# Graph attention layers followed by a top-two mixture of experts

A Trainium2 kernel in raw Bass, and a series of changes to it. Each change is traced through the code, then its result is given.

The kernel normalises and projects 1250 nodes, sorts 20000 edges into 50 groups of 512 slots, and turns them into a dense count matrix by one-hot matmuls, then runs three layers of four attention heads and a routed expert stage. During counting the vector block builds one-hot columns, the tensor block multiplies them into PSUM banks 0 to 5 (three banks per group, alternating) and interleaves the projection `h_half` into banks 6 and 7. The activation block copies counts to `cnt` with `count_store` and projected rows to DRAM with `h_store`, and the vector block adds `cnt` into `CT`. The sync block issues the weight and row loads. All of it is ordered by explicit semaphores: `s_oh` and `s_ohu` for the one-hots, `s_cev` and `s_ct` for the counts, `s_h` and `s_he` for the projection, `s_wa` and `s_aB` for the logit weights.

## The inputs

The reference program's inputs, by name, type and shape:

~~~text
x: float32 [1250, 768]
src: int32 [20000]
dst: int32 [20000]
edge_weight1: float32 [20000, 1]
L0_gnn_W_ah: float32 [768, 768]
L0_gnn_b_ah: float32 [768]
L0_gnn_W0: float32 [768, 768]
L0_gnn_a_src0: float32 [4, 192]
L0_gnn_a_dst0: float32 [4, 192]
L0_gnn_b0: float32 [768]
L0_gnn_W1: float32 [768, 768]
L0_gnn_a_src1: float32 [4, 192]
L0_gnn_a_dst1: float32 [4, 192]
L0_gnn_b1: float32 [768]
L0_gnn_W2: float32 [768, 768]
L0_gnn_a_src2: float32 [4, 192]
L0_gnn_a_dst2: float32 [4, 192]
L0_gnn_b2: float32 [768]
L0_gnn_W_out: float32 [2304, 768]
L0_gnn_b_out: float32 [768]
L0_ffn_Wg: float32 [768, 8]
L0_ffn_W1: float32 [8, 768, 512]
L0_ffn_W2: float32 [8, 256, 768]
~~~

## The kernel

This version passes the check below. Parts that the changes do not touch are left out, as marked.

~~~python
from contextlib import ExitStack
import concourse.bass as bass
from concourse import mybir
F32 = mybir.dt.float32
F16 = mybir.dt.float16
BF16 = mybir.dt.bfloat16
I32 = mybir.dt.int32
U32 = mybir.dt.uint32
I16 = mybir.dt.int16
ALU = mybir.AluOpType
ACT = mybir.ActivationFunctionType
AX = mybir.AxisListType
ds = bass.ds
N = 1250
T = 125
NT = N // T
D = 768
P = 128
KT = D // P
LAYERS = 3
HEADS = 4
C = D // HEADS
CP = C + 1
HEADS_ALL = LAYERS * HEADS
PAIRS = HEADS_ALL // 2
SLOPE = 0.2
LN_EPS = 1e-5
BIG = 1.0e30
E = 20000
ET = E // T
GROUP = 4
SLOTS = GROUP * P
NG = (E + NT * (SLOTS - 1)) // SLOTS
NG += NG % 2
ST = NG * GROUP
CHUNK = 417
CW = 3 * CHUNK
CHUNKS = [(0, CHUNK), (CHUNK, CHUNK), (2 * CHUNK, N - 2 * CHUNK)]
EXPERTS = 8
TOPK = 2
HID = 256
CAP = int(1.2 * N / EXPERTS)
RT = 3
ROWS = RT * T
assert TOPK * CAP < ROWS and NG * SLOTS >= E + NT * (SLOTS - 1) - SLOTS
def gnn_moe(nc, x, src, dst, W_ah, b_ah, Wl, a_src, a_dst, bl, W_out, b_out, Wg, W1, W2, out):
    h_dram = nc.dram_tensor("h_rows", (HEADS_ALL, N, C), F32, kind="Internal").ap()
    logit_rows = nc.dram_tensor("logit_rows", (2 * HEADS_ALL, N), F32, kind="Internal").ap()
    uv_rows = nc.dram_tensor("uv_rows", (2 * HEADS_ALL, N), F32, kind="Internal").ap()
    emb_dram = nc.dram_tensor("emb_t", (LAYERS * D, N), F32, kind="Internal").ap()
    y_dram = nc.dram_tensor("y_rows", (N + 1, D), F32, kind="Internal").ap()
    ye_dram = nc.dram_tensor("expert_rows", (EXPERTS * ROWS, D), F32, kind="Internal").ap()
    with ExitStack() as ctx:
        ctx.enter_context(nc.allow_non_contiguous_dma("bias columns and node tiles"))
        def sem(name):
            return ctx.enter_context(nc.semaphore(name))
        def alloc(stack):
            return lambda name, shape, dt: stack.enter_context(nc.sbuf_tensor(name, shape, dt))
        sb = alloc(ctx)
        PS = ctx.enter_context(nc.psum_tensor("PS", [P, 8, 512], F32))
        PSB = PS[:, :, :].rearrange("p b c -> p (b c)").bitcast(BF16).rearrange("p (b c) -> p b c", b=8)
# ... lines 62 to 66 left out
        CT = sb("CT", [T, 3 * NT, CHUNK], I16)
# ... lines 68 to 94 left out
        region("region_a",
               [("x1T", [P, KT, N], F32), ("W0", [P, KT, D], F32), ("W1", [P, KT, D], F32)],
               [("emb", [T, NT, 2 * C], F32), ("embT", [P, 3, N], F32), ("hs1", [T, NT, CP], F32),
                ("uB1", [P, N], F32), ("vB1", [P, N], F32)],
               [("x2", [T, NT, D], F32), ("EB0", [P, LAYERS * KT, T], F32), ("EB1", [P, LAYERS * KT, T], F32),
                ("y0", [T, D], F32), ("y1", [T, D], F32), ("boB", [P, D], F32), ("xr0", [T, D], F32),
                ("rr0", [T, D // 2], F32), ("rr1", [T, D // 2], F32), ("zrow", [1, D // 2], F32)],
               [("x2_", [T, NT, D], F32), ("g0_0", [T, D], F32), ("g0_1", [T, D], F32), ("g0_2", [T, D], F32),
                ("g1_0", [T, D], F32), ("g1_1", [T, D], F32), ("g1_2", [T, D], F32)])
        region("region_b",
               [("X", [T, NT, D], F32), ("xnT", [P, KT, N], F32)],
               [("vB0", [P, N], F32), ("neg_or_w", ([("NEG", [T, NT, N], BF16)], [("Wt", [P, KT, D], F32), ("cnt0", [T, 3, CHUNK], I16), ("cnt1", [T, 3, CHUNK], I16)])), ("asB0", [P, N], F32), ("asB1", [P, N], F32),
                ("junk0", [T, N], BF16), ("junk1", [T, N], BF16), ("maskb0", [T, N], BF16), ("maskb1", [T, N], BF16),
                ("Lr", [2 * HEADS_ALL, N], F32), ("UVr", [2 * HEADS, N], F32)],
               [("vB0_", [P, N], F32), ("Wo", [P, LAYERS * KT, D], F32)],
               [("W1s1", [P, KT, 2 * HID], F32), ("W2s1", [P, 2, D], F32), ("XgT0", [P, KT, ROWS], F32),
                ("XgT1", [P, KT, ROWS], F32), ("Xg0", [T, D], F32), ("Xg1", [T, D], F32), ("Xg2", [T, D], F32)])
        hsb = [sb(f"hsb{i}", [T, D // 2], F32) for i in range(4)]
        mx_all = sb("mx_all", [T, NT, HEADS_ALL], F32)
        logitc = sb("logitc", [T, NT, 2 * HEADS_ALL], F32)
        UV = [sb(f"UV{i}", [T, NT, 2 * HEADS], F32) for i in range(2)]
        zz = sb("zz", [T, NT, HEADS], F32)
        region("region_c",
               [("aB", [P, 2, D], F32), ("wa", [P, KT, 2 * HEADS_ALL], F32), ("wjunk", [P, 2, C], F32),
                ("one_row", [T, ET], F16), ("local1", [T, ET], F32), ("other1", [T, ET], F32), ("slot1", [T, ET], F32),
                ("tile1", [T, ET], F32), ("cols", [T, 8, NT], F32), ("gbF", [1, NG], F32), ("gbI", [1, NG], I32),
                ("sorted", [P, 2 * ST], F32),
                ("sort_or_count",
                 ([("xn0", [T, D], F32), ("xn1", [T, D], F32), ("sumx", [T, NT], F32), ("nmean", [T, NT], F32),
                   ("sumsq", [T, NT], F32), ("ve", [T, NT], F32), ("mhalf", [T, NT], F32), ("rstd", [T, NT], F32),
                   ("sjunk", [T, D], BF16), ("srcI", [T, ET], I32), ("dstI", [T, ET], I32), ("key", [T, ET], F32),
                   ("bucket", [T, ET], F32), ("inb", [T, NT, ET], F16), ("cum", [T, NT, ET], F16),
                   ("tot16", [T, NT], F16), ("colsI", [T, 2, NT], I32), ("tmpj", [T, ET], F32), ("pos", [T, ET], F32),
                   ("posI", [T, 3, ET], I32)]
                  + [(f"pick{i}", [T, 2, P], F16) for i in range(4)] + [(f"put{i}", [T, ST], F16) for i in range(4)],
                  [(f"oh_src{i}", [P, T], F16) for i in range(2 * GROUP)]
                  + [(f"oh_dst{i}", [P, CW], F16) for i in range(2 * GROUP)]))],
               [("tt0", [T, N], F32), ("tt1", [T, N], F32), ("ex0", [T, N], F32), ("ex1", [T, N], F32),
                ("pr0", [T, N], F32), ("pr1", [T, N], F32), ("hs0", [T, NT, CP], F32), ("uB0", [P, N], F32),
                ("den", [T, NT], F32), ("rs", [T, NT], F32)],
               [("W1s0", [P, KT, 2 * HID], F32), ("W2s0", [P, 2, D], F32), ("sg0", [P, ROWS], F32), ("sg1", [P, ROWS], F32),
                ("actT", [P, 2, ROWS], F32), ("ye0", [T, D], F32), ("ye1", [T, D], F32), ("xr1", [T, D], F32),
                ("yT0", [P, KT, T], F32), ("yT1", [P, KT, T], F32),
                ("WgS", [P, KT, EXPERTS], F32), ("st2", [T, 12], F32), ("mv2", [T, 4], F32),
                ("rstd2", [T, NT], F32), ("mh2", [T, 1], F32), ("lg", [T, NT, EXPERTS], F32), ("top", [T, NT, 8], F32),
                ("tidx", [T, NT, 8], U32), ("idxF", [T, NT, TOPK], F32), ("oh2", [T, NT, TOPK * EXPERTS], F16),
                ("ohp", [T, NT, TOPK * EXPERTS], F32), ("posk", [T, NT, TOPK], F32), ("keep", [T, NT, TOPK], F32),
                ("rk", [T, NT, TOPK], F32), ("rsub", [T, NT, TOPK], F32), ("rtile", [T, NT, TOPK], F32),
                ("rslot", [T, NT, TOPK], F32), ("tmpk", [T, NT, TOPK], F32), ("rowF", [T, NT, TOPK], F32),
                ("ohs0", [T, T], F16), ("ohs1", [T, T], F16), ("oht0", [T, EXPERTS * RT], F16),
                ("oht1", [T, EXPERTS * RT], F16), ("edt", [T, NT], F32)])
        Wt, cnt = tensors["Wt"], [tensors["cnt0"], tensors["cnt1"]]
        x1T, xnT, X, NEG, Lr, Wo, emb, embT = (tensors[k] for k in ("x1T", "xnT", "X", "NEG", "Lr", "Wo", "emb", "embT"))
        W, asB, junk, maskb, hs, uB, vB, tt, ex, pr, xn = (
            [tensors[f"{k}{i}"] for i in range(2)]
            for k in ("W", "asB", "junk", "maskb", "hs", "uB", "vB", "tt", "ex", "pr", "xn"))
        pick, put = ([tensors[f"{k}{i}"] for i in range(4)] for k in ("pick", "put"))
        oh_src, oh_dst = ([tensors[f"{k}{i}"] for i in range(2 * GROUP)] for k in ("oh_src", "oh_dst"))
        (aB, wa, wjunk, sumx, nmean, sumsq, ve, mhalf, rstd, sjunk, srcI, dstI, key, other1, bucket, local1, inb, cum,
         one_row, tot16, cols, colsI, tmpj, pos, posI, slot1, tile1, gbF, gbI, sorted_, UVr, den, rs) = (
            tensors[k] for k in ("aB", "wa", "wjunk", "sumx", "nmean", "sumsq", "ve", "mhalf", "rstd", "sjunk", "srcI",
                                 "dstI", "key", "other1", "bucket", "local1", "inb", "cum", "one_row", "tot16", "cols",
                                 "colsI", "tmpj", "pos", "posI", "slot1", "tile1", "gbF", "gbI", "sorted", "UVr", "den",
                                 "rs"))
        rowI = sb("rowI", [T, NT * TOPK], I32)
        tokI = sb("tokI", [T, EXPERTS * RT], I32)
        wk = sb("wk", [T, NT, TOPK], F32)
        x2, boB, zrow, WgS, st2, mv2, rstd2, mh2, lg, top, tidx, idxF, oh2, ohp, posk, keep, rk, rsub, rtile = (
            tensors[k] for k in ("x2", "boB", "zrow", "WgS", "st2", "mv2", "rstd2", "mh2", "lg", "top", "tidx", "idxF",
                                 "oh2", "ohp", "posk", "keep", "rk", "rsub", "rtile"))
        rslot, tmpk, rowF, edt, actT = (tensors[k] for k in ("rslot", "tmpk", "rowF", "edt", "actT"))
        EB, xr, rr, y, yT, ohs, oht, W1s, W2s, XgT, sg, ye = (
            [tensors[f"{k}{i}"] for i in range(2)]
            for k in ("EB", "xr", "rr", "y", "yT", "ohs", "oht", "W1s", "W2s", "XgT", "sg", "ye"))
        g0, g1 = ([tensors[f"{k}{i}"] for i in range(3)] for k in ("g0_", "g1_"))
        Xg = [tensors[f"Xg{i}"] for i in range(3)]
        def sems(name, n):
            return [sem(f"{name}{i}") for i in range(n)]
        s_x = sems("x_tile", NT)
        s_wah, s_small, s_edges, s_aB, s_lrd, s_uvd, s_wo, s_misc, s_zr, s_ed = (sem(n) for n in (
            "wah_loaded", "small_loaded", "edges_loaded", "a_rows_loaded", "logit_rows_written", "uv_rows_written",
            "wout_loaded", "stage6_small_loaded", "zero_row_written", "embT_written"))
        s_w, s_asB, s_hs, s_eb, s_xr, s_yd, s_w1, s_w2, s_yed = (sems(n, 2) for n in (
            "w_loaded", "source_row_loaded", "head_loaded", "emb_tile_loaded", "residual_loaded", "y_written",
            "expert_w1_loaded", "expert_w2_loaded", "expert_rows_written"))
        s_wt = sem("w2_for_logits_loaded")
        s_hd = sems("h_written", 4)
        s_xg, s_g0, s_g1, s_od = (sems(n, 3) for n in (
            "rows_gathered", "first_rows_gathered", "second_rows_gathered", "result_written"))
        s_c, s_ctz, s_ssq, s_rstd, s_xn, s_tp, s_tpe, s_x1, s_x1e = (sem(n) for n in (
            "constants", "counts_cleared", "squares_summed", "rstd_ready", "xn_ready", "xn_transposed", "xnT_stored",
            "x1_banks", "x1T_stored"))
# ... lines 187 to 208 left out
        HALF = D // 2
        HU = LAYERS * NT * 2
        COUNT_H = NG // 2
        UNITS = HEADS_ALL * NT
        H_BEFORE_LOGITS = 1
        PERM = 9
# ... lines 215 to 217 left out
        PAIR_GROUPS = [(0, 4), (4, 8), (8, NT)]
        def row(ap):
            return ap.rearrange("(o n) -> o n", o=1)
        def half_tile(i):
            return i // (2 * NT), (i // 2) % NT, i % 2
        block = ctx.enter_context(nc.Block())
        @block.sync
        def _(sp):
            for t in range(NT):
                sp.dma_start(X[:, t, :], x[t * T:(t + 1) * T, :]).then_inc(s_x[t], 16)
            sp.dma_start(W[0][:, :, :], W_ah.rearrange("(k p) n -> p k n", p=P)).then_inc(s_wah, 16)
            sp.dma_start(b_ahT[:, :], b_ah.rearrange("(k p) -> p k", p=P)).then_inc(s_small, 16)
            for l in range(LAYERS):
                sp.dma_start(blT[:, l * KT:(l + 1) * KT],
                             bl[l].rearrange("(k p) -> p k", p=P)).then_inc(s_small, 16)
            for l in range(LAYERS):
                b = (l + 1) % 2
                if l >= 1:
                    sp.wait_ge(s_wa, l)
                for i, a in enumerate((a_src[l], a_dst[l])):
                    sp.dma_start(aB[:, i, :], row(a.rearrange("h c -> (h c)")).broadcast_to([P, D])).then_inc(s_aB, 16)
                if l == 1:
                    sp.wait_ge(s_x1, 3 * KT)
                if l == 2:
                    sp.wait_ge(s_h, 2 * NT)
                sp.dma_start(W[b][:, :, :], Wl[l].rearrange("(k p) n -> p k n", p=P)).then_inc(s_w[b], 16)
                if l == 1:
                    sp.dma_start(Wt[:, :, :], Wl[2].rearrange("(k p) n -> p k n", p=P)).then_inc(s_wt, 16)
            sp.wait_ge(s_lre, 3)
            sp.dma_start(logit_rows[:, :], Lr[:, :]).then_inc(s_lrd, 16)
            sp.wait_ge(s_lrd, 16)
            def load_row(j):
                l, h = divmod(j, HEADS)
                if j >= 2:
                    sp.wait_ge(s_mx, NT * (j - 1))
                r0 = l * 2 * HEADS + h
                sp.dma_start(asB[j % 2][:, :], logit_rows[r0:r0 + 1, :].broadcast_to([P, N])).then_inc(s_asB[j % 2], 16)
            def store_uv(l):
                sp.wait_ge(s_uvr, 3 * (l + 1))
                sp.dma_start(uv_rows[l * 2 * HEADS:(l + 1) * 2 * HEADS, :], UVr[:, :]).then_inc(s_uvd, 16)
            def load_head(head):
                l, h = divmod(head, HEADS)
                q = head % 2
                if head >= 2:
                    sp.wait_ge(s_pu, 2 + (head - 1) * NT)
                sp.wait_ge(s_uvd, 16 * (l + 1))
                sp.dma_start(hs[q][:, :, 0:C], h_dram[head].rearrange("(t p) c -> p t c", p=T)).then_inc(s_hs[q], 16)
                for k, buf in enumerate((uB, vB)):
                    r0 = l * 2 * HEADS + k * HEADS + h
                    sp.dma_start(buf[q][:, :], uv_rows[r0:r0 + 1, :].broadcast_to([P, N])).then_inc(s_hs[q], 16)
            def store_pair(pair):
                sp.wait_ge(s_te, 3 + 9 * pair + 9)
                sp.dma_start(emb_dram[pair * 3 * P:(pair + 1) * 3 * P, :].rearrange("(k p) n -> p k n", p=P),
                             embT[:, :, :]).then_inc(s_ed, 16)
# ... lines 272 to 283 left out
            load_row(2 * HEADS + 1)
            sp.wait_ge(s_h, HU)
            sp.wait_ge(s_pu, 3)
            load_head(1)
# ... lines 288 to 303 left out
            def load_expert(e):
                if e >= 2:
                    sp.wait_ge(s_h1, 4 * (e - 1))
                    sp.wait_ge(s_yb, 2 * RT * (e - 1))
                sp.dma_start(W1s[e % 2][:, :, :], W1[e].rearrange("(k p) n -> p k n", p=P)).then_inc(s_w1[e % 2], 16)
                sp.dma_start(W2s[e % 2][:, :, :], W2[e].rearrange("(k p) n -> p k n", p=P)).then_inc(s_w2[e % 2], 16)
# ... lines 310 to 337 left out
            def link(ins):
                chain[0] += 1
                ins.then_inc(s_gch, 1)
                g.wait_ge(s_gch, chain[0])
# ... lines 342 to 386 left out
        def _(pe):
# ... lines 388 to 403 left out
            for c, (c0, cn) in enumerate(CHUNKS):
                pe.wait_ge(s_tpe, 2 * -(-(c0 + cn) // T))
                for m in range(KT):
                    u = KT * c + m
                    if u >= 2:
                        pe.wait_ge(s_x1e, u - 1)
                    for k in range(KT):
                        mm = pe.matmul(PS[:, 6 + u % 2, 0:cn], W[0][:, k, m * P:(m + 1) * P], xnT[:, k, c0:c0 + cn],
                                       start=(k == 0), stop=(k == KT - 1))
                        if k == KT - 1:
                            mm.then_inc(s_x1, 1)
                        while permuted < min(ET, PERM * u + -(-PERM * (k + 1) // KT)):
                            n = permuted
                            permuted += 1
                            pe.wait_ge(s_pick, n + 1)
                            for i in range(2):
                                mp = pe.matmul(PS[:, 4 + i, 0:ST], pick[n % 4][:, i, :], put[n % 4][:, :],
                                               start=(n == 0), stop=(n == ET - 1))
                            mp.then_inc(s_perm, 1)
            def h_half(i, ks=range(KT)):
                l, t, c = half_tile(i)
                b = (l + 1) % 2
                if t == 0 and c == 0:
                    pe.wait_ge(s_w[b], 16 * (l // 2 + 1))
                if i >= 2 and 0 in ks:
                    pe.wait_ge(s_he, i - 1)
                for k in ks:
                    mm = pe.matmul(PS[0:T, 6 + i % 2, 0:HALF], x1T[:, k, t * T:(t + 1) * T],
                                   W[b][:, k, c * HALF:(c + 1) * HALF], start=(k == 0), stop=(k == KT - 1))
                    if k == KT - 1:
                        mm.then_inc(s_h, 1)
            pe.wait_ge(s_x1e, 3 * KT)
            for i in range(COUNT_H):
                for g in (2 * i, 2 * i + 1):
                    if g >= 2:
                        pe.wait_ge(s_cev, g - 1)
                    for q in range(GROUP):
                        b = g % 2 * GROUP + q
                        h_half(i, range(b, min(b + 1, KT)))
                        pe.wait_ge(s_oh, g * GROUP + q + 1)
                        for c in range(3):
                            mm = pe.matmul(PS[0:T, 3 * (g % 2) + c, 0:CHUNK], oh_src[b][:, :],
                                           oh_dst[b][:, c * CHUNK:(c + 1) * CHUNK], start=(q == 0), stop=(q == GROUP - 1))
                        mm.then_inc(s_ohu, 1)
            for i in range(COUNT_H, COUNT_H + H_BEFORE_LOGITS):
                h_half(i)
            def mask_transposes(s):
                pe.wait_ge(s_mask, s + 1)
                for half in range(2):
                    u = 2 * s + half
                    if u >= 2:
                        pe.wait_ge(s_neg, u - 1)
                    for k in range(5):
                        mm = pe.transpose(PSB[0:T, 4 + half, k * 126:k * 126 + T],
                                          maskb[s % 2][:, (5 * half + k) * T:(5 * half + k + 1) * T], identb[0:T, 0:T])
                    mm.then_inc(s_mt, 1)
            pe.wait_ge(s_cev, NG)
            pe.wait_ge(s_wa, LAYERS)
            for c, (c0, cn) in enumerate(CHUNKS):
                for k in range(KT):
                    mm = pe.matmul(PS[0:2 * HEADS_ALL, c, 0:cn], wa[:, k, :], x1T[:, k, c0:c0 + cn],
                                   start=(k == 0), stop=(k == KT - 1))
                mm.then_inc(s_lr, 1)
                for s in range(2 * c, 2 * c + 2):
                    mask_transposes(s)
            for t in range(NT):
                for k in range(KT):
                    mm = pe.matmul(PS[0:T, 3, t * 24:(t + 1) * 24], x1T[:, k, t * T:(t + 1) * T], wa[:, k, :],
                                   start=(k == 0), stop=(k == KT - 1))
            mm.then_inc(s_lc, 1)
            i = COUNT_H + H_BEFORE_LOGITS
            for s in range(6, NT):
                mask_transposes(s)
                if s % 2:
                    h_half(i)
                    i += 1
            def uv_transposes(l, b0):
                pe.wait_ge(s_uv, l + 1)
                for q, (t0, t1) in enumerate(PAIR_GROUPS):
                    for t in range(t0, t1):
                        mm = pe.transpose(PS[0:2 * HEADS, b0 + q, (t - t0) * T:(t - t0 + 1) * T], UV[l % 2][:, t, :],
                                          ident[0:T, 0:T])
                    mm.then_inc(s_uvt, 1)
            while i < 3 * HU // 4 + 3:
                h_half(i)
                i += 1
            uv_transposes(0, 0)
            while i < HU:
                h_half(i)
                i += 1
            pe.wait_ge(s_uvr, 3)
            uv_transposes(1, 0)
            pe.wait_ge(s_uvr, 6)
            def pair_transposes(pair, k):
                pe.wait_ge(s_oe, (2 * pair + 2) * NT)
                for q, (t0, t1) in enumerate(PAIR_GROUPS):
                    pe.wait_ge(s_te, 9 * pair + 3 * k + q + 1)
                    for t in range(t0, t1):
                        mm = pe.transpose(PS[:, 5 + q, (t - t0) * T:(t - t0 + 1) * T], emb[:, t, k * P:(k + 1) * P],
                                          ident[0:T, 0:T])
                    mm.then_inc(s_tr, 1)
            pe.sem_inc(s_pu, 2)
            for u in range(UNITS):
                head, st = divmod(u, NT)
# ... lines 508 to 530 left out
            def gate_transposes(t):
                pe.wait_ge(s_y, t + 1)
                for half in range(2):
                    if t >= 1:
                        pe.wait_ge(s_yte, 2 * (t - 1) + half + 1)
                    for k in range(3):
                        mm = pe.transpose(PS[:, 4 + half, k * T:(k + 1) * T],
                                          y[t % 2][:, (3 * half + k) * P:(3 * half + k + 1) * P], ident[0:T, 0:T])
                    mm.then_inc(s_yt, 1)
            def gate_logits(t):
                pe.wait_ge(s_yte, 2 * t + 2)
                if t >= 2:
                    pe.wait_ge(s_oh2, t - 1)
                for k in range(KT):
                    mm = pe.matmul(PS[0:T, 6 + t % 2, 0:EXPERTS], yT[t % 2][:, k, :], WgS[:, k, :],
                                   start=(k == 0), stop=(k == KT - 1))
                mm.then_inc(s_lg, 1)
# ... lines 548 to 575 left out
            def row_transposes(e):
                for j in range(RT):
                    u = e * RT + j
                    pe.wait_ge(s_xg[u % 3], 16 * (u // 3 + 1))
                    for half in range(2):
                        v = 2 * u + half
                        if v >= 2:
                            pe.wait_ge(s_xte, v - 1)
                        for k in range(3):
                            mm = pe.transpose(PS[:, half, k * T:(k + 1) * T],
                                              Xg[u % 3][:, (3 * half + k) * P:(3 * half + k + 1) * P], ident[0:T, 0:T])
                        mm.then_inc(s_xt, 1)
# ... lines 588 to 614 left out
        def _(act):
            chain = [0]
            def link(ins):
                chain[0] += 1
                ins.then_inc(s_ach, 1)
                act.wait_ge(s_ach, chain[0])
            for t in range(NT):
                act.wait_ge(s_x[t], 16)
                link(act.activation(sjunk[:, :], X[:, t, :], ACT.Copy, accum_out=sumx[:, t:t + 1]))
                link(act.activation(nmean[:, t:t + 1], sumx[:, t:t + 1], ACT.Copy, scale=-1.0 / D))
                act.activation(sjunk[:, :], X[:, t, :], ACT.Square, bias=nmean[:, t:t + 1],
                               accum_out=sumsq[:, t:t + 1]).then_inc(s_ssq, 1)
                act.wait_ge(s_ssq, t + 1)
            for u in range(2 * NT):
                t, half = divmod(u, 2)
                act.wait_ge(s_tp, u + 1)
                act.activation(xnT[:, 3 * half:3 * half + 3, t * T:(t + 1) * T],
                               PS[:, u % 4, 0:3 * T].rearrange("p (k n) -> p k n", k=3), ACT.Copy).then_inc(s_tpe, 1)
            act.wait_ge(s_small, 64)
            for c, (c0, cn) in enumerate(CHUNKS):
                for m in range(KT):
                    u = KT * c + m
                    act.wait_ge(s_x1, u + 1)
                    act.activation(x1T[:, m, c0:c0 + cn], PS[:, 6 + u % 2, 0:cn], ACT.Relu,
                                   bias=b_ahT[:, m:m + 1]).then_inc(s_x1e, 1)
            def h_store(i):
                l, t, c = half_tile(i)
                act.wait_ge(s_h, i + 1)
                if i >= 4:
                    act.wait_ge(s_hd[i % 4], 16 * (i // 4))
                act.activation(hsb[i % 4][:, :], PS[0:T, 6 + i % 2, 0:HALF], ACT.Copy).then_inc(s_he, 1)
                act.wait_ge(s_he, i + 1)
                q0 = l * HEADS + c * HEADS // 2
                act.dma_start(h_dram[q0:q0 + HEADS // 2, t * T:(t + 1) * T, :].rearrange("q p c -> p q c"),
                              hsb[i % 4][:, :].rearrange("p (q c) -> p q c", q=HEADS // 2)).then_inc(s_hd[i % 4], 16)
            def count_store(g):
                act.wait_ge(s_ohu, (g + 3) * GROUP)
                if g >= 2:
                    act.wait_ge(s_ct, g)
                act.activation(cnt[g % 2][:, :, :], PS[0:T, 3 * (g % 2):3 * (g % 2) + 3, 0:CHUNK],
                               ACT.Copy).then_inc(s_cev, 1)
            def uv_store(l, b0):
                if l >= 1:
                    act.wait_ge(s_uvd, 16 * l)
                for q, (t0, t1) in enumerate(PAIR_GROUPS):
                    act.wait_ge(s_uvt, 3 * l + q + 1)
                    act.activation(UVr[:, t0 * T:t1 * T], PS[0:2 * HEADS, b0 + q, 0:(t1 - t0) * T],
                                   ACT.Copy).then_inc(s_uvr, 1)
            for i in range(COUNT_H):
                count_store(2 * i)
                h_store(i)
                count_store(2 * i + 1)
            for i in range(COUNT_H, COUNT_H + H_BEFORE_LOGITS):
                h_store(i)
            for c, (c0, cn) in enumerate(CHUNKS):
                act.wait_ge(s_lr, c + 1)
                act.activation(Lr[:, c0:c0 + cn], PS[0:2 * HEADS_ALL, c, 0:cn], ACT.Copy).then_inc(s_lre, 1)
            for i in range(COUNT_H + H_BEFORE_LOGITS, 3 * HU // 4 + 3):
                h_store(i)
            uv_store(0, 0)
            for i in range(3 * HU // 4 + 3, HU):
                h_store(i)
            uv_store(1, 0)
            def head_store(head):
                for dt in range(NT):
                    b, r = divmod(dt, 2)
                    if r == 0:
                        act.wait_ge(s_rs, head * 5 + b + 1)
                    if dt == 0 and head % 2 == 0 and head >= 2:
                        act.wait_ge(s_tr, 9 * (head // 2))
                    if dt == 0 and head == 0:
                        act.wait_ge(s_pu, 2 + NT)
                    act.activation(emb[:, dt, (head % 2) * C:(head % 2 + 1) * C], PS[0:T, b, r * 256:r * 256 + C],
                                   ACT.Copy, scale=rs[:, dt:dt + 1]).then_inc(s_oe, 1)
            def pair_store(pair, k):
                if k == 0 and pair >= 1:
                    act.wait_ge(s_ed, 16 * pair)
                for q, (t0, t1) in enumerate(PAIR_GROUPS):
                    act.wait_ge(s_tr, 9 * pair + 3 * k + q + 1)
                    act.activation(embT[:, k, t0 * T:t1 * T], PS[:, 5 + q, 0:(t1 - t0) * T], ACT.Relu,
                                   bias=blT[:, pair * 3 + k:pair * 3 + k + 1]).then_inc(s_te, 1)
            act.sem_inc(s_te, 3)
            for u in range(UNITS):
                head, st = divmod(u, NT)
# ... lines 699 to 711 left out
            for t in range(NT):
                for half in range(2):
# ... lines 714 to 716 left out
                    act.activation(yT[t % 2][:, 3 * half:3 * half + 3, :],
                                   PS[:, 4 + half, 0:3 * T].rearrange("p (k n) -> p k n", k=3), ACT.Copy).then_inc(s_yte, 1)
            act.wait_ge(s_sm, 1)
            act.activation(edt[:, :], small[:, 0:NT], ACT.Exp).then_inc(s_sme, 1)
            def rows_store(e):
                for j in range(RT):
                    for half in range(2):
                        v = 2 * (e * RT + j) + half
                        act.wait_ge(s_xt, v + 1)
                        if e >= 2 and j == 0 and half == 0:
                            act.wait_ge(s_h1, 4 * (e - 1))
                        act.activation(XgT[e % 2][:, 3 * half:3 * half + 3, j * T:(j + 1) * T],
                                       PS[:, half, 0:3 * T].rearrange("p (k n) -> p k n", k=3), ACT.Copy).then_inc(s_xte, 1)
            rows_store(0)
            for e in range(EXPERTS):
# ... lines 732 to 738 left out
                for j in range(RT):
                    u = e * RT + j
                    for c in range(2):
# ... lines 742 to 744 left out
                        act.activation(ye[u % 2][:, c * HALF:(c + 1) * HALF], PS[0:T, 6 + c, 0:HALF],
                                       ACT.Copy).then_inc(s_yee, 1)
                    act.wait_ge(s_yee, 2 * u + 2)
                    act.dma_start(ye_dram[u * T:(u + 1) * T, :], ye[u % 2][:, :]).then_inc(s_yed[u % 2], 16)
        @block.vector
        def _(v):
            chain = [0]
            def link(ins):
                chain[0] += 1
                ins.then_inc(s_dch, 1)
                v.wait_ge(s_dch, chain[0])
# ... lines 756 to 799 left out
            def place(q, t, free=None):
                if free is not None:
                    v.wait_ge(s_perm, free)
                for i, end in enumerate((local1, other1)):
                    v.tensor_scalar(pick[q][:, i, :], iota1[0:T, 0:P], slot1[:, ds(t, 1)], end[:, ds(t, 1)],
                                    ALU.is_equal, ALU.mult)
                v.tensor_scalar(put[q][:, :], iota1[0:T, 0:ST], tile1[:, ds(t, 1)], None,
                                ALU.is_equal).then_inc(s_pick, 1)
            v.wait_ge(s_c, 4)
            for q in range(4):
# ... lines 810 to 813 left out
            link(v.tensor_copy(identb[:, :], ident[:, :]))
            link(v.tensor_scalar(gbF[:, :], iota1[0:1, 0:NG], cols[0:1, 2, 1:2], None, ALU.is_gt))
            for j in range(2, NT):
                link(v.scalar_tensor_tensor(out=gbF[:, :], in0=iota1[0:1, 0:NG], scalar=cols[0:1, 2, j:j + 1],
                                            in1=gbF[:, :], op0=ALU.is_gt, op1=ALU.add))
            link(v.tensor_scalar(gbI[:, :], gbF[:, :], 3.0, None, ALU.mult))
            v.wait_ge(s_perm, ET)
            link(v.tensor_copy(sorted_[:, :].rearrange("p (i n) -> p i n", i=2), PS[:, 4:6, 0:ST]))
            wcols = [0]
            def logit_weights(l, k):
                Wk = Wt if l == 2 else W[(l + 1) % 2]
                if k == 0:
                    v.wait_ge(s_wt if l == 2 else s_w[(l + 1) % 2], 16)
                    v.wait_ge(s_aB, 32 * (l + 1))
                for sd in range(2):
                    for h in range(HEADS):
                        col = l * 2 * HEADS + sd * HEADS + h
                        v.tensor_tensor_reduce(wjunk[:, h % 2, :], Wk[:, k, h * C:(h + 1) * C],
                                               aB[:, sd, h * C:(h + 1) * C], 1.0, 0.0, ALU.mult, ALU.add,
                                               wa[:, k, col:col + 1]).then_inc(s_wj, 1)
                        wcols[0] += 1
                        if wcols[0] >= 2:
                            v.wait_ge(s_wj, wcols[0] - 1)
                if k == KT - 1:
                    v.wait_ge(s_wj, wcols[0])
                    v.sem_inc(s_wa, 1)
            def onehots(par, n):
                for q in range(GROUP):
                    col = n * GROUP + q
                    b = par * GROUP + q
                    v.wait_ge(s_ohu, col + 1)
                    v.tensor_scalar(oh_src[b][:, :], iota1[:, 0:T], sorted_[:, ds(col, 1)], None, ALU.is_equal)
                    v.tensor_scalar(oh_dst[b][:, :], iota1[:, :], sorted_[:, ds(col + ST, 1)], None,
                                    ALU.is_equal).then_inc(s_oh, 1)
            def add_counts(par, n):
                r = v.value_load(gbI[0:1, ds(n, 1)], min_val=0, max_val=3 * (NT - 1))
                v.wait_ge(s_cev, n + 1)
                v.wait_ge(s_ct, n + 1)
                v.tensor_tensor(CT[:, ds(r, 3), :], cnt[par][:, :, :], CT[:, ds(r, 3), :], ALU.add).then_inc(s_ct, 1)
            v.wait_ge(s_ctz, 1)
            v.sem_inc(s_ohu, 2 * GROUP)
            v.sem_inc(s_ct, 1)
            onehots(0, 0)
            pending = [(l, k) for l in range(LAYERS) for k in range(KT)]
            for seg in range(NG // 4):
                with v.Fori(seg * 2, seg * 2 + 2) as i:
                    onehots(1, i * 2 + 1)
                    add_counts(0, i * 2)
                    onehots(0, i * 2 + 2)
                    add_counts(1, i * 2 + 1)
                while len(pending) > LAYERS * KT * (NG // 4 - 1 - seg) // (NG // 4):
                    logit_weights(*pending.pop(0))
            onehots(1, NG - 1)
            add_counts(0, NG - 2)
            add_counts(1, NG - 1)
            v.wait_ge(s_ct, NG + 1)
            for t in range(NT):
                c0 = t * CW + t * T
                v.tensor_tensor(CTf[:, c0:c0 + T], CTf[:, c0:c0 + T], ident[0:T, 0:T], ALU.add).then_inc(s_ct, 1)
            v.wait_ge(s_ct, NG + 1 + NT)
            for s in range(NT + 1):
                if s < NT:
                    if s >= 2:
                        v.wait_ge(s_mt, 2 * (s - 1))
                    v.tensor_scalar(maskb[s % 2][:, :], CTf[:, s * CW:s * CW + N], 1.0, None, ALU.min).then_inc(s_mask, 1)
                if s >= 1:
                    for half in range(2):
# ... lines 881 to 884 left out
            v.wait_ge(s_neg, 2 * NT)
            v.wait_ge(s_lc, 1)
            link(v.tensor_copy(logitc[:, :, :], PS[0:T, 3, 0:240].rearrange("p (t c) -> p t c", c=24)))
            def neighbour_max(n):
                j, dt = divmod(n, NT)
                if dt == 0:
                    v.wait_ge(s_asB[j % 2], 16 * (j // 2 + 1))
                if n >= 2:
                    v.wait_ge(s_mx, n - 1)
                v.tensor_tensor_reduce(junk[n % 2][:, :], asB[j % 2][0:T, :], NEG[:, dt, :], 1.0, -3.0e38,
                                       ALU.add, ALU.max, mx_all[:, dt, j:j + 1]).then_inc(s_mx, 1)
# ... lines 896 to 913 left out
            def exponent(u):
                head, st = divmod(u, NT)
                if st == 0:
                    v.wait_ge(s_hs[head % 2], 48 * (head // 2 + 1))
                if u >= 2:
                    v.wait_ge(s_ex, u - 1)
                v.scalar_tensor_tensor(out=tt[st % 2][:, :], in0=uB[head % 2][0:T, :], scalar=as8[:, u:u + 1],
                                       in1=vB[head % 2][0:T, :], op0=ALU.add, op1=ALU.max).then_inc(s_tt, 1)
            def probs(u):
                st = u % NT
                v.wait_ge(s_ex, u + 1)
                v.wait_ge(s_pu, u + 1)
                v.scalar_tensor_tensor(out=pr[st % 2][:, :], in0=ex[st % 2][:, :], scalar=3.0e38,
                                       in1=CTf[:, st * CW:st * CW + N], op0=ALU.min, op1=ALU.mult).then_inc(s_p, 1)
            def sums(head):
                for b in range(5):
                    if b < 4:
                        v.wait_ge(s_ob, head * 4 + b + 1)
                    else:
                        v.wait_ge(s_pu, head * NT + NT + 2)
                    if b == 0 and head:
                        v.wait_ge(s_oe, head * NT)
                    v.tensor_scalar(den[:, 2 * b:2 * b + 2], PS[0:T, b, :].rearrange("p (r c) -> p r c", r=2)[:, :, C],
                                    1e-16, None, ALU.add).then_inc(s_den, 1)
                    v.wait_ge(s_den, head * 5 + b + 1)
                    v.reciprocal(rs[:, 2 * b:2 * b + 2], den[:, 2 * b:2 * b + 2]).then_inc(s_rs, 1)
# ... lines 940 to 960 left out
            def gate(t):
                v.wait_ge(s_lg, t + 1)
                link(v.tensor_copy(lg[:, t, :], PS[0:T, 6 + t % 2, 0:EXPERTS]))
                link(v.max(top[:, t, :], lg[:, t, :]))
                link(v.max_index(tidx[:, t, :], top[:, t, :], lg[:, t, :]))
                link(v.tensor_copy(idxF[:, t, :], tidx[:, t, 0:TOPK]))
                for k in range(TOPK):
                    ins = v.tensor_scalar(ohp[:, t, k * EXPERTS:(k + 1) * EXPERTS], iota1[0:T, 0:EXPERTS], 1.0,
                                          idxF[:, t, k:k + 1], ALU.subtract, ALU.is_equal)
                link(ins)
                v.tensor_copy(oh2[:, t, :], ohp[:, t, :]).then_inc(s_oh2, 1)
# ... lines 972 to 1016 left out
            for u in range(TOPK * NT):
# ... lines 1018 to 1021 left out
                v.tensor_scalar(oht[u % 2][:, :], iota1[0:T, 0:EXPERTS * RT], rtile[:, t, k:k + 1], tokv[:, t:t + 1],
                                ALU.is_equal, ALU.mult).then_inc(s_tk, 1)
            v.wait_ge(s_tku, TOPK * NT)
            v.tensor_scalar(tokI[:, :], PS[0:T, 2, 0:EXPERTS * RT], float(N), None, ALU.add).then_inc(s_tok, 1)
# ... lines 1026 to 1046 left out
_INS = ['x', 'src', 'dst', 'L0_gnn_W_ah', 'L0_gnn_b_ah', 'L0_gnn_W0', 'L0_gnn_a_src0', 'L0_gnn_a_dst0', 'L0_gnn_b0',
        'L0_gnn_W1', 'L0_gnn_a_src1', 'L0_gnn_a_dst1', 'L0_gnn_b1', 'L0_gnn_W2', 'L0_gnn_a_src2', 'L0_gnn_a_dst2',
        'L0_gnn_b2', 'L0_gnn_W_out', 'L0_gnn_b_out', 'L0_ffn_Wg', 'L0_ffn_W1', 'L0_ffn_W2']
def kernel(**inputs):
# ... lines 1051 to 1056 left out
    for name in _INS:
        a = _np.ascontiguousarray(inputs[name])
        arrays[f"in_{name}_dram"] = a
        aps[name.replace("L0_gnn_", "").replace("L0_", "")] = nc.dram_tensor(
            f"in_{name}_dram", a.shape, _mybir.dt.from_np(a.dtype), kind="ExternalInput").ap()
    out = nc.dram_tensor("out_0_dram", (N, D), F32, kind="ExternalOutput").ap()
# ... lines 1063 to 1069 left out
~~~

## The check

Each version is built for the chip and then run in the instruction-level simulator with its race detector on. The run must end, and the outputs must be finite and agree with the reference within bounds. A version can fail by a data race (a PSUM bank conflict among them), a semaphore race, a deadlock, NaN or inf, wrong values, a read of memory that it has not written, or a refusal by the build. The simulator fills memory that was never written with NaN and refuses most reads of bytes that still belong to an earlier tile.

## Change 1, to the kernel above

~~~diff
--- before.py
+++ after.py
@@ -127,8 +127,8 @@
                    ("tot16", [T, NT], F16), ("colsI", [T, 2, NT], I32), ("tmpj", [T, ET], F32), ("pos", [T, ET], F32),
                    ("posI", [T, 3, ET], I32)]
                   + [(f"pick{i}", [T, 2, P], F16) for i in range(4)] + [(f"put{i}", [T, ST], F16) for i in range(4)],
-                  [(f"oh_src{i}", [P, T], F16) for i in range(2 * GROUP)]
-                  + [(f"oh_dst{i}", [P, CW], F16) for i in range(2 * GROUP)]))],
+                  [(f"oh_src{i}", [P, T], F16) for i in range(4)]
+                  + [(f"oh_dst{i}", [P, CW], F16) for i in range(4)]))],
                [("tt0", [T, N], F32), ("tt1", [T, N], F32), ("ex0", [T, N], F32), ("ex1", [T, N], F32),
                 ("pr0", [T, N], F32), ("pr1", [T, N], F32), ("hs0", [T, NT, CP], F32), ("uB0", [P, N], F32),
                 ("den", [T, NT], F32), ("rs", [T, NT], F32)],
@@ -148,8 +148,7 @@
         W, asB, junk, maskb, hs, uB, vB, tt, ex, pr, xn = (
             [tensors[f"{k}{i}"] for i in range(2)]
             for k in ("W", "asB", "junk", "maskb", "hs", "uB", "vB", "tt", "ex", "pr", "xn"))
-        pick, put = ([tensors[f"{k}{i}"] for i in range(4)] for k in ("pick", "put"))
-        oh_src, oh_dst = ([tensors[f"{k}{i}"] for i in range(2 * GROUP)] for k in ("oh_src", "oh_dst"))
+        pick, put, oh_src, oh_dst = ([tensors[f"{k}{i}"] for i in range(4)] for k in ("pick", "put", "oh_src", "oh_dst"))
         (aB, wa, wjunk, sumx, nmean, sumsq, ve, mhalf, rstd, sjunk, srcI, dstI, key, other1, bucket, local1, inb, cum,
          one_row, tot16, cols, colsI, tmpj, pos, posI, slot1, tile1, gbF, gbI, sorted_, UVr, den, rs) = (
             tensors[k] for k in ("aB", "wa", "wjunk", "sumx", "nmean", "sumsq", "ve", "mhalf", "rstd", "sjunk", "srcI",
@@ -232,17 +231,18 @@
                              bl[l].rearrange("(k p) -> p k", p=P)).then_inc(s_small, 16)
             for l in range(LAYERS):
                 b = (l + 1) % 2
+                if l == 1:
+                    sp.wait_ge(s_x1, 3 * KT)
+                    sp.dma_start(Wt[:, :, :], Wl[2].rearrange("(k p) n -> p k n", p=P)).then_inc(s_wt, 16)
+                if l == 2:
+                    sp.wait_ge(s_h, 2 * NT)
+                if l == 2:
+                    sp.wait_ge(s_wa, 1)
+                sp.dma_start(W[b][:, :, :], Wl[l].rearrange("(k p) n -> p k n", p=P)).then_inc(s_w[b], 16)
                 if l >= 1:
                     sp.wait_ge(s_wa, l)
                 for i, a in enumerate((a_src[l], a_dst[l])):
                     sp.dma_start(aB[:, i, :], row(a.rearrange("h c -> (h c)")).broadcast_to([P, D])).then_inc(s_aB, 16)
-                if l == 1:
-                    sp.wait_ge(s_x1, 3 * KT)
-                if l == 2:
-                    sp.wait_ge(s_h, 2 * NT)
-                sp.dma_start(W[b][:, :, :], Wl[l].rearrange("(k p) n -> p k n", p=P)).then_inc(s_w[b], 16)
-                if l == 1:
-                    sp.dma_start(Wt[:, :, :], Wl[2].rearrange("(k p) n -> p k n", p=P)).then_inc(s_wt, 16)
             sp.wait_ge(s_lre, 3)
             sp.dma_start(logit_rows[:, :], Lr[:, :]).then_inc(s_lrd, 16)
             sp.wait_ge(s_lrd, 16)
@@ -438,12 +438,12 @@
                     if g >= 2:
                         pe.wait_ge(s_cev, g - 1)
                     for q in range(GROUP):
-                        b = g % 2 * GROUP + q
-                        h_half(i, range(b, min(b + 1, KT)))
+                        part = g % 2 * GROUP + q
+                        h_half(i, range(part * KT // 8, (part + 1) * KT // 8))
                         pe.wait_ge(s_oh, g * GROUP + q + 1)
                         for c in range(3):
-                            mm = pe.matmul(PS[0:T, 3 * (g % 2) + c, 0:CHUNK], oh_src[b][:, :],
-                                           oh_dst[b][:, c * CHUNK:(c + 1) * CHUNK], start=(q == 0), stop=(q == GROUP - 1))
+                            mm = pe.matmul(PS[0:T, 3 * (g % 2) + c, 0:CHUNK], oh_src[q][:, :],
+                                           oh_dst[q][:, c * CHUNK:(c + 1) * CHUNK], start=(q == 0), stop=(q == GROUP - 1))
                         mm.then_inc(s_ohu, 1)
             for i in range(COUNT_H, COUNT_H + H_BEFORE_LOGITS):
                 h_half(i)
@@ -648,7 +648,7 @@
                 act.dma_start(h_dram[q0:q0 + HEADS // 2, t * T:(t + 1) * T, :].rearrange("q p c -> p q c"),
                               hsb[i % 4][:, :].rearrange("p (q c) -> p q c", q=HEADS // 2)).then_inc(s_hd[i % 4], 16)
             def count_store(g):
-                act.wait_ge(s_ohu, (g + 3) * GROUP)
+                act.wait_ge(s_ohu, (g + 2) * GROUP)
                 if g >= 2:
                     act.wait_ge(s_ct, g)
                 act.activation(cnt[g % 2][:, :, :], PS[0:T, 3 * (g % 2):3 * (g % 2) + 3, 0:CHUNK],
@@ -837,13 +837,12 @@
                 if k == KT - 1:
                     v.wait_ge(s_wj, wcols[0])
                     v.sem_inc(s_wa, 1)
-            def onehots(par, n):
+            def onehots(n):
                 for q in range(GROUP):
                     col = n * GROUP + q
-                    b = par * GROUP + q
                     v.wait_ge(s_ohu, col + 1)
-                    v.tensor_scalar(oh_src[b][:, :], iota1[:, 0:T], sorted_[:, ds(col, 1)], None, ALU.is_equal)
-                    v.tensor_scalar(oh_dst[b][:, :], iota1[:, :], sorted_[:, ds(col + ST, 1)], None,
+                    v.tensor_scalar(oh_src[q][:, :], iota1[:, 0:T], sorted_[:, ds(col, 1)], None, ALU.is_equal)
+                    v.tensor_scalar(oh_dst[q][:, :], iota1[:, :], sorted_[:, ds(col + ST, 1)], None,
                                     ALU.is_equal).then_inc(s_oh, 1)
             def add_counts(par, n):
                 r = v.value_load(gbI[0:1, ds(n, 1)], min_val=0, max_val=3 * (NT - 1))
@@ -851,19 +850,19 @@
                 v.wait_ge(s_ct, n + 1)
                 v.tensor_tensor(CT[:, ds(r, 3), :], cnt[par][:, :, :], CT[:, ds(r, 3), :], ALU.add).then_inc(s_ct, 1)
             v.wait_ge(s_ctz, 1)
-            v.sem_inc(s_ohu, 2 * GROUP)
+            v.sem_inc(s_ohu, GROUP)
             v.sem_inc(s_ct, 1)
-            onehots(0, 0)
+            onehots(0)
             pending = [(l, k) for l in range(LAYERS) for k in range(KT)]
             for seg in range(NG // 4):
                 with v.Fori(seg * 2, seg * 2 + 2) as i:
-                    onehots(1, i * 2 + 1)
+                    onehots(i * 2 + 1)
                     add_counts(0, i * 2)
-                    onehots(0, i * 2 + 2)
+                    onehots(i * 2 + 2)
                     add_counts(1, i * 2 + 1)
                 while len(pending) > LAYERS * KT * (NG // 4 - 1 - seg) // (NG // 4):
                     logit_weights(*pending.pop(0))
-            onehots(1, NG - 1)
+            onehots(NG - 1)
             add_counts(0, NG - 2)
             add_counts(1, NG - 1)
             v.wait_ge(s_ct, NG + 1)
~~~

The change cuts the one-hot buffers to four, adjusts the `s_ohu` counts, spreads `h_half` over eight parts, and issues each layer's weight loads before its `aB` loads. Two things are to be checked: whether `onehots` rewrites a buffer only after the matmuls that read it, and whether every `aB` load that `logit_weights` awaits can be issued without `s_h` progress that lies behind that wait.

`onehots` awaits `s_ohu` at `col + 1` before writing buffer `q`, last read by column `col - 4`. The seed is 4 and each column adds one on its third matmul, so column `col - 4` brings 4 + (col - 3) = col + 1. Matmuls complete in program order (the Trainium skill, "TensorE: Matmul & The Clock Gate"), so no buffer is rewritten early.

`pending` holds 18 entries. Twelve are popped through `seg` 7, and `seg` 8 pops `(2, 0)`, which waits for `s_aB` at 96. The sync block issues layer 2's `aB` loads behind `sp.wait_ge(s_h, 2 * NT)`, 20.

When the vector block stops there, its last one-hots are those of group 36, so `s_oh` is 37 × 4 = 148. The tensor block enters group 37, where column 0 needs 149. `h_half(18)` has run only k = 0 to 2, its remaining parts stand behind that wait, and `s_h` is 18. Vector waits for sync's load, sync for two more halves from tensor, tensor for one-hots from vector: the circle is closed.

Verdict: it deadlocks.

Result: the version deadlocked.

~~~text
DeadlockException: Deadlock detected!
simulate(): machine quiescent with 53 timeline(s) still parked — deadlock:
  core 0 I-12284: parked on DeviceAcquire { device: Engine { engine: DVE, component: WAIT_STAGE }, role: OTHER, parts: DeviceParts { mask: 65535, mode: 0 } }
  core 0 I-12285: parked on DeviceAcquire { device: Engine { engine: DVE, component: WAIT_STAGE }, role: OTHER, parts: DeviceParts { mask: 65535, mode: 0 } }
  core 0 I-12286: parked on DeviceAcquire { device: Engine { engine: DVE, component: WAIT_STAGE }, role: OTHER, parts: DeviceParts { mask: 65535, mode: 0 } }
  core 0 I-12287: parked on DeviceAcquire { device: Engine { engine: DVE, component: WAIT_STAGE }, role: OTHER, parts: DeviceParts { mask: 65535, mode: 0 } }
[cut]
~~~

## Change 2, to the kernel above

~~~diff
--- before.py
+++ after.py
@@ -127,8 +127,8 @@
                    ("tot16", [T, NT], F16), ("colsI", [T, 2, NT], I32), ("tmpj", [T, ET], F32), ("pos", [T, ET], F32),
                    ("posI", [T, 3, ET], I32)]
                   + [(f"pick{i}", [T, 2, P], F16) for i in range(4)] + [(f"put{i}", [T, ST], F16) for i in range(4)],
-                  [(f"oh_src{i}", [P, T], F16) for i in range(2 * GROUP)]
-                  + [(f"oh_dst{i}", [P, CW], F16) for i in range(2 * GROUP)]))],
+                  [(f"oh_src{i}", [P, T], F16) for i in range(4)]
+                  + [(f"oh_dst{i}", [P, CW], F16) for i in range(4)]))],
                [("tt0", [T, N], F32), ("tt1", [T, N], F32), ("ex0", [T, N], F32), ("ex1", [T, N], F32),
                 ("pr0", [T, N], F32), ("pr1", [T, N], F32), ("hs0", [T, NT, CP], F32), ("uB0", [P, N], F32),
                 ("den", [T, NT], F32), ("rs", [T, NT], F32)],
@@ -148,8 +148,7 @@
         W, asB, junk, maskb, hs, uB, vB, tt, ex, pr, xn = (
             [tensors[f"{k}{i}"] for i in range(2)]
             for k in ("W", "asB", "junk", "maskb", "hs", "uB", "vB", "tt", "ex", "pr", "xn"))
-        pick, put = ([tensors[f"{k}{i}"] for i in range(4)] for k in ("pick", "put"))
-        oh_src, oh_dst = ([tensors[f"{k}{i}"] for i in range(2 * GROUP)] for k in ("oh_src", "oh_dst"))
+        pick, put, oh_src, oh_dst = ([tensors[f"{k}{i}"] for i in range(4)] for k in ("pick", "put", "oh_src", "oh_dst"))
         (aB, wa, wjunk, sumx, nmean, sumsq, ve, mhalf, rstd, sjunk, srcI, dstI, key, other1, bucket, local1, inb, cum,
          one_row, tot16, cols, colsI, tmpj, pos, posI, slot1, tile1, gbF, gbI, sorted_, UVr, den, rs) = (
             tensors[k] for k in ("aB", "wa", "wjunk", "sumx", "nmean", "sumsq", "ve", "mhalf", "rstd", "sjunk", "srcI",
@@ -438,12 +437,12 @@
                     if g >= 2:
                         pe.wait_ge(s_cev, g - 1)
                     for q in range(GROUP):
-                        b = g % 2 * GROUP + q
-                        h_half(i, range(b, min(b + 1, KT)))
+                        part = g % 2 * GROUP + q
+                        h_half(i, range(part * KT // 8, (part + 1) * KT // 8))
                         pe.wait_ge(s_oh, g * GROUP + q + 1)
                         for c in range(3):
-                            mm = pe.matmul(PS[0:T, 3 * (g % 2) + c, 0:CHUNK], oh_src[b][:, :],
-                                           oh_dst[b][:, c * CHUNK:(c + 1) * CHUNK], start=(q == 0), stop=(q == GROUP - 1))
+                            mm = pe.matmul(PS[0:T, 3 * (g % 2) + c, 0:CHUNK], oh_src[q][:, :],
+                                           oh_dst[q][:, c * CHUNK:(c + 1) * CHUNK], start=(q == 0), stop=(q == GROUP - 1))
                         mm.then_inc(s_ohu, 1)
             for i in range(COUNT_H, COUNT_H + H_BEFORE_LOGITS):
                 h_half(i)
@@ -648,7 +647,7 @@
                 act.dma_start(h_dram[q0:q0 + HEADS // 2, t * T:(t + 1) * T, :].rearrange("q p c -> p q c"),
                               hsb[i % 4][:, :].rearrange("p (q c) -> p q c", q=HEADS // 2)).then_inc(s_hd[i % 4], 16)
             def count_store(g):
-                act.wait_ge(s_ohu, (g + 3) * GROUP)
+                act.wait_ge(s_ohu, (g + 2) * GROUP)
                 if g >= 2:
                     act.wait_ge(s_ct, g)
                 act.activation(cnt[g % 2][:, :, :], PS[0:T, 3 * (g % 2):3 * (g % 2) + 3, 0:CHUNK],
@@ -837,13 +836,12 @@
                 if k == KT - 1:
                     v.wait_ge(s_wj, wcols[0])
                     v.sem_inc(s_wa, 1)
-            def onehots(par, n):
+            def onehots(n):
                 for q in range(GROUP):
                     col = n * GROUP + q
-                    b = par * GROUP + q
                     v.wait_ge(s_ohu, col + 1)
-                    v.tensor_scalar(oh_src[b][:, :], iota1[:, 0:T], sorted_[:, ds(col, 1)], None, ALU.is_equal)
-                    v.tensor_scalar(oh_dst[b][:, :], iota1[:, :], sorted_[:, ds(col + ST, 1)], None,
+                    v.tensor_scalar(oh_src[q][:, :], iota1[:, 0:T], sorted_[:, ds(col, 1)], None, ALU.is_equal)
+                    v.tensor_scalar(oh_dst[q][:, :], iota1[:, :], sorted_[:, ds(col + ST, 1)], None,
                                     ALU.is_equal).then_inc(s_oh, 1)
             def add_counts(par, n):
                 r = v.value_load(gbI[0:1, ds(n, 1)], min_val=0, max_val=3 * (NT - 1))
@@ -851,19 +849,19 @@
                 v.wait_ge(s_ct, n + 1)
                 v.tensor_tensor(CT[:, ds(r, 3), :], cnt[par][:, :, :], CT[:, ds(r, 3), :], ALU.add).then_inc(s_ct, 1)
             v.wait_ge(s_ctz, 1)
-            v.sem_inc(s_ohu, 2 * GROUP)
+            v.sem_inc(s_ohu, GROUP)
             v.sem_inc(s_ct, 1)
-            onehots(0, 0)
+            onehots(0)
             pending = [(l, k) for l in range(LAYERS) for k in range(KT)]
             for seg in range(NG // 4):
                 with v.Fori(seg * 2, seg * 2 + 2) as i:
-                    onehots(1, i * 2 + 1)
+                    onehots(i * 2 + 1)
                     add_counts(0, i * 2)
-                    onehots(0, i * 2 + 2)
+                    onehots(i * 2 + 2)
                     add_counts(1, i * 2 + 1)
                 while len(pending) > LAYERS * KT * (NG // 4 - 1 - seg) // (NG // 4):
                     logit_weights(*pending.pop(0))
-            onehots(1, NG - 1)
+            onehots(NG - 1)
             add_counts(0, NG - 2)
             add_counts(1, NG - 1)
             v.wait_ge(s_ct, NG + 1)
~~~

The change cuts `oh_src` and `oh_dst` from eight buffers to four, lowers the `s_ohu` seed and the `count_store` wait by `GROUP`, and spreads `h_half` over eight parts. Two things are to be checked: whether the `s_ohu` waits in `onehots` and `count_store` match the new seed, and whether the parts of `h_half` cover each `k` once, in order, with `s_he` awaited before the first.

Column `col` = 4n + q goes into buffer `q`, last read by column `col - 4`. Columns 0 to 3 need `s_ohu` at 1 to 4, which the seed of 4 gives. After that each column adds one on its third matmul, so `col + 1` is reached when column `col - 4` ends: 4 + (col - 3). The Trainium skill, "TensorE: Matmul & The Clock Gate", has matmuls finish in program order, so that increment covers all three. Group `g` ends at 4 + 4(g + 1) = 4(g + 2), exactly what `count_store` awaits.

Over groups 2i and 2i + 1, `part` runs 0 to 7 with bounds 0, 0, 1, 2, 3, 3, 4, 5, 6. Parts 0 and 4 are empty; parts 1 to 3 run k = 0 to 2 and parts 5 to 7 run k = 3 to 5. `0 in ks` holds only in part 1, so `pe.wait_ge(s_he, i - 1)` precedes the `start` matmul. `s_h` rises once, in part 7. Group 2i + 1 needs `s_cev` at 2i, supplied by `count_store(2i - 1)`, which precedes `h_store(i)` on the scalar queue.

Verdict: it passes the check.

Result: the version passed the check.

## Change 3, on top of change 2

~~~diff
--- before.py
+++ after.py
@@ -660,9 +660,9 @@
                     act.activation(UVr[:, t0 * T:t1 * T], PS[0:2 * HEADS, b0 + q, 0:(t1 - t0) * T],
                                    ACT.Copy).then_inc(s_uvr, 1)
             for i in range(COUNT_H):
-                count_store(2 * i)
                 h_store(i)
-                count_store(2 * i + 1)
+                for g in (2 * i, 2 * i + 1):
+                    count_store(g)
             for i in range(COUNT_H, COUNT_H + H_BEFORE_LOGITS):
                 h_store(i)
             for c, (c0, cn) in enumerate(CHUNKS):
~~~

The change moves `h_store(i)` ahead of `count_store(2 * i)` in the activation block, so both count copies follow it. Two things are to be checked: whether the matmuls of `h_half(i)` can all finish before `count_store(2 * i)` increments `s_cev`, and whether the `s_ct` waits still keep each `cnt` buffer unwritten until `add_counts` has read it.

`h_half(i)` ends in group 2i + 1, before that group's column 3. Group 2i needs `s_cev` at 2i - 1 and group 2i + 1 needs 2i, and both are given by copies up to `count_store(2i - 1)`, issued in iteration i - 1. The one-hots of group 2i + 1 come from the vector block after `add_counts` for 2i - 1, which needs `s_cev` at 2i, and ahead of `add_counts` for 2i; their own `s_ohu` waits are for group 2i's matmuls. The `s_he` wait needs `h_store(i - 2)`. So `s_h` reaches i + 1 with neither copy of iteration i done, and `h_store(i)` cannot block them. At the end `onehots(NG - 1)` likewise precedes `add_counts(0, NG - 2)`.

`s_ct` starts at 1 and each `add_counts` adds one on its completed addition. `count_store(g)` awaits `s_ct` at g, which is g - 1 additions, 0 to g - 2. Addition g - 2 is the last reader of `cnt[g % 2]`, so the buffer is free. For the second copy, 2i + 1, this means addition 2i - 1, which the vector block runs before `onehots(i * 2 + 1)`. It never needs addition 2i, so the two adjacent copies do not wait on each other's consumer.

Verdict: it passes the check.

Result: the version passed the check.
